# A change to a kernel

A Trainium2 kernel in raw Bass. Each change is traced through the code before it is run; then its result is given, and at the end why.

## The inputs

The reference program's inputs, by name, type and shape:

~~~text
x: float32 [4, 512, 512]
fside_BxSx1_0: float32 [4, 512, 1]
cond_2048: float32 [4, 512]
L0_ffn_gate_w: float32 [64, 512]
L0_ffn_w_gate: float32 [64, 512, 352]
L0_ffn_w_up: float32 [64, 512, 352]
L0_ffn_w_down: float32 [64, 352, 512]
L0_ffn_sh_gate: float32 [704, 512]
L0_ffn_sh_up: float32 [704, 512]
L0_ffn_sh_down: float32 [512, 704]
L1_cond_b: float32 [512]
L1_ffn_W1: float32 [7, 512, 512]
L1_ffn_Wg: float32 [7, 512, 512]
L1_ffn_W2: float32 [7, 512, 512]
L1_ffn_Ws1: float32 [512, 512]
L1_ffn_Wsg: float32 [512, 512]
L1_ffn_Ws2: float32 [512, 512]
L1_ffn_gate_w: float32 [512, 7]
L1_ffn_gate_b: float32 [7]
L1_ffn_biases: float32 [7]
~~~

## The kernel

This version passes the check below. Parts that the changes do not touch are left out, as marked.

~~~python
from contextlib import ExitStack
import concourse.bass as bass
from concourse import mybir
ALU = mybir.AluOpType
ACT = mybir.ActivationFunctionType
AX = mybir.AxisListType.X
F32, F32R, BF16 = mybir.dt.float32, mybir.dt.float32r, mybir.dt.bfloat16
I32, U32 = mybir.dt.int32, mybir.dt.uint32
P = 128
B, S, D = 4, 512, 512
T = B * S
TB = S // P
TT = T // P
DC = D // P
KEEP = 5120
E0, K0, F0, CAP = 64, 6, 352, 128
HALVES = 2
F0C = [(0, 128), (128, 128), (256, 96)]
E1, K1 = 7, 3
# ... lines 20 to 26 left out
COARSE, FINE = 1152, 896
# ... lines 28 to 35 left out
class Chain:
    def __init__(self, eng, sem):
        self.eng, self.sem, self.n, self.i, self.per = eng, sem, 0, None, 0
    def did(self, ins):
        ins.then_inc(self.sem, 1)
        self.n += 1
        return self.n
    def at(self, n):
        return n if self.i is None else self.i * self.per + n
    def wait(self, n=None):
        self.eng.wait_ge(self.sem, self.at(self.n if n is None else n))
# ... lines 47 to 52 left out
def build(nc, x, fside, cond, gate0, w_gate, w_up, w_down, sh_in, sh_down, conv_b, w_res,
          gate1, gate1_b, biases, c_f32, c_i32, out):
    with ExitStack() as ctx:
        def sb(name, shape, dt=F32, till=ctx):
            return till.enter_context(nc.sbuf_tensor(name, shape, dt))
        def sem(name):
            return ctx.enter_context(nc.semaphore(name))
        def dram(name, shape, dt=F32):
            return nc.dram_tensor(name, shape, dt, kind="Internal").ap()
        mask_rows = dram("mask_rows", (T + P, D), BF16)
        acc0 = dram("acc0", (T + P, D))
        y_rows = dram("y_rows", (T + P, D))
        slots0 = dram("slots0", (P * E0, 2))
        slots1 = dram("slots1", (P * COLS1, 2))
        SLOT = 3 * DC * D
        misc = sb("misc", [P, 9000])
# ... lines 69 to 71 left out
        early = ctx.enter_context(ExitStack())
# ... lines 73 to 75 left out
        PS = [ctx.enter_context(nc.psum_tensor(f"ps{i}", [P, 512], F32)) for i in range(8)]
        ident, ones, tri = cf[:, CF_ID:CF_ID + P], cf[:, CF_ONE:CF_ONE + P], cf[:, CF_TRI:CF_TRI + P]
        identb, trib, onesb = (cb[:, c:c + P] for c in (CF_ID, CF_TRI, CF_ONE))
        def take(region, at, words, dt=F32):
            v = region[:, at:at + words]
            return v if dt == F32 else v.bitcast(dt)
# ... lines 82 to 109 left out
        MZ = 110 + COLS1 * 2
        zeros = take(misc, MZ, D)
        M2 = MZ + D + 20
        assert MZ == 336
        x_t = x.rearrange("(t p) d -> p t d", p=P)
        x_in = [sem(f"x_in{b}") for b in range(B)]
        const_in, side_in, shw_in, init_out = sem("const_in"), sem("side_in"), sem("shw_in"), sem("init_out")
        empty_ready, cand_ready, counted_a, halved = sem("empty_ready"), sem("cand_ready"), sem("counted_a"), sem("halved")
        max_ready, exp_ready, scored, diag_set = sem("max_ready"), sem("exp_ready"), sem("scored"), sem("diag_set")
        counted, totalled, split = sem("counted"), sem("totalled"), sem("split")
        dve_did = sem("dve_did")
        with nc.Block() as block:
            @block.sync
            def _(sp):
# ... lines 124 to 132 left out
                for h in range(HALVES):
                    sp.dma_start(sh_dw[:, 3 * h:3 * h + 2, :],
                                 sh_down[h * F0:h * F0 + 256, :].rearrange("(c p) n -> p c n", p=P)).then_inc(shw_in, 16)
                    sp.dma_start(sh_dw[0:96, 3 * h + 2, :], sh_down[h * F0 + 256:(h + 1) * F0, :]).then_inc(shw_in, 16)
# ... lines 137 to 143 left out
                sp.dma_start(mask_rows[T:T + P, :], zeros[:, 0:D // 2].bitcast(BF16)).then_inc(init_out, 16)
# ... lines 145 to 148 left out
            def _(dve):
# ... lines 150 to 177 left out
                def count(b, i, coarse):
                    if later(i, b):
                        dve.wait_ge(counted, 4 * i + b)
                    own_, at, n = (val16, cand16, COARSE) if coarse else (val, candf, FINE)
# ... lines 182 to 244 left out
            def _(act):
# ... lines 246 to 251 left out
                for b in range(B):
                    c = slice(b * TB * S, (b + 1) * TB * S)
                    act.wait_ge(diag_set, b + 1)
                    act.copy(val16[:, c], upper[:, c]).then_inc(halved, 1)
# ... lines 256 to 276 left out
            def _(pool):
# ... lines 278 to 285 left out
                pool.tensor_tensor(sh_lo, sh_w, sh_hi, ALU.subtract).then_inc(split, 1)
            @block.tensor
            def _(pe):
# ... lines 289 to 306 left out
        xT = mask_cols
# ... lines 308 to 339 left out
        (g_ready, sil_ready, u_ready, gu_ready, t_ready, ht_ready, d_ready, o_ready, tie_in, tie_ready, mask_ready,
         xt_ready, xtn_ready, xt_moved, log_ready, lm_ready, exp_done, sel_ready, pos_ready, scat_ready, scat_done,
         mask_out, pool_step, dve_step, dve2) = (sem(n) for n in names.split())
        o_out = [sem(f"o_out{i}") for i in range(2)]
        xr_in = [sem(f"xr_in{i}") for i in range(2)]
        gate_ps, up_ps, t_ps, d_ps, xt_ps, tie_ps, log_ps, pos_ps = PS
# ... lines 346 to 350 left out
        with nc.Block() as block:
            @block.sync
            def _(sp):
# ... lines 354 to 377 left out
            def _(pool):
# ... lines 379 to 387 left out
            def _(act):
                def copy_x(b, t):
                    act.wait_ge(xt_ready, b * TB + t + 1)
                    act.copy(xTn[:, t * DC * P:(t + 1) * DC * P], xt_psb).then_inc(xtn_ready, 1)
# ... lines 392 to 395 left out
                def item(b, m):
                    n = b * ITEMS + m
                    act.wait_ge(g_ready, n + 1)
                    if later(b, m):
                        act.wait_ge(gu_ready, n)
                    act.activation(sil, gate_ps[:, 0:F0], ACT.Silu).then_inc(sil_ready, 1)
                def copy_h(b, m):
                    act.wait_ge(t_ready, b * ITEMS + m + 1)
                    act.copy(hT[:, 0:2, :], t_ps[:, 0:256].rearrange("p (c n) -> p c n", c=2))
                    act.copy(hT[0:96, 2, :], t_ps[0:96, 256:384]).then_inc(ht_ready, 1)
                def batch(b, more):
                    act.wait_ge(xtn_ready, TB * (b + 1))
                    act.wait_ge(log_ready, b + 1)
                    if later(b):
                        act.wait_ge(u_ready, b * ITEMS)
                    act.copy(xT[:, :], xTn).then_inc(xt_moved, 1)
# ... lines 412 to 431 left out
            def _(dve):
# ... lines 433 to 442 left out
                def tie_counts():
# ... lines 444 to 451 left out
                    dve.tensor_tensor(rcex[:, 4:5], gecnt, rcex[:, 4:5], ALU.subtract).then_inc(tie_in, 1)
                def make_mask(b):
# ... lines 454 to 466 left out
                    dve.tensor_tensor(mask, ge, eq, ALU.subtract).then_inc(mask_ready, 1)
                def best(b):
# ... lines 469 to 477 left out
                    dve.tensor_tensor(lm, log_ps[:, 0:TB * E0].rearrange("p (t e) -> p t e", e=E0),
                                      largest.broadcast_to([P, TB, E0]), ALU.subtract).then_inc(lm_ready, 1)
                    dve.tensor_tensor(td, top, largest.broadcast_to([P, TB, 8]), ALU.subtract).then_inc(lm_ready, 1)
# ... lines 481 to 504 left out
                def place(b):
# ... lines 506 to 508 left out
                    own.did(dve.tensor_tensor(prod.rearrange("p (t k e) -> p t k e", k=K0, e=E0),
                                              oh.rearrange("p (t k e) -> p t k e", k=K0, e=E0),
                                              pos.unsqueeze(2).broadcast_to([P, TB, K0, E0]), ALU.mult))
                    own.wait()
                    own.did(dve.tensor_tensor(carry, carry, seltot, ALU.add))
                    own.did(dve.tensor_reduce(posk, prod.rearrange("p (j e) -> p j e", e=E0), AX, ALU.add))
                    own.wait()
                    own.did(dve.tensor_scalar(over, posk, float(CAP), OUT_OF_BOUNDS, ALU.is_ge, ALU.mult))
                    own.did(dve.scalar_tensor_tensor(posk, posk, float(E0), idxf, ALU.mult, ALU.add))
                    own.wait()
                    dve.tensor_tensor(dest, posk, over, ALU.add).then_inc(scat_ready, 1)
                def item(b, m):
                    n = b * ITEMS + m
                    dve.wait_ge(u_ready, n + 1)
                    dve.wait_ge(sil_ready, n + 1)
                    dve.tensor_tensor(gu, sil, up_ps[:, 0:F0], ALU.mult).then_inc(gu_ready, 1)
# ... lines 525 to 531 left out
                def batch(b, more):
                    nxt = b + 1
                    for m in range(ITEMS):
# ... lines 535 to 539 left out
                        if m == 0:
                            at_value(nxt)
# ... lines 542 to 547 left out
                        elif m == 2:
                            make_mask(nxt)
                        elif m == 6:
                            best(nxt)
                            one_hot(nxt)
                    residual(b, TB - 1)
                    if more:
                        weights(nxt)
                        place(nxt)
# ... lines 557 to 567 left out
                with dve.Fori(1, B - 1) as i:
# ... lines 569 to 574 left out
            def _(pe):
# ... lines 576 to 579 left out
                def turn(b, t):
# ... lines 581 to 583 left out
                    for c in range(DC):
                        mm = pe.transpose(xt_psb[:, c * P:(c + 1) * P], mask[:, t * S + c:(t + 1) * S:DC], identb)
                    mm.then_inc(xt_ready, 1)
                def logits(b):
                    pe.wait_ge(xtn_ready, TB * (b + 1))
                    for t in range(TB):
                        for c in range(DC):
                            mm = pe.matmul(log_ps[:, t * E0:(t + 1) * E0], xTn[:, (t * DC + c) * P:(t * DC + c + 1) * P],
                                           gate0_w[:, c, :], start=c == 0, stop=c == DC - 1)
                    mm.then_inc(log_ready, 1)
                def positions(b):
                    pe.wait_ge(sel_ready, b + 1)
                    for t in range(TB):
                        to = pos_ps[:, t * E0:(t + 1) * E0]
# ... lines 598 to 600 left out
                        mm = pe.matmul(to, onesb, carry, start=False, stop=True)
                    mm.then_inc(pos_ready, 1)
                def product(m, bank, column):
                    for c in range(DC):
                        for part in (sh_hi, sh_lo):
                            mm = pe.matmul(bank[:, 0:F0], xT[:, (m // 2 * DC + c) * P:(m // 2 * DC + c + 1) * P],
                                           part[:, c, column:column + F0], start=c == 0 and part is sh_hi,
                                           stop=c == DC - 1 and part is sh_lo)
                    return mm
                def gate(b, m):
                    if later(b, m):
                        pe.wait_ge(sil_ready, b * ITEMS + m)
                    product(m, gate_ps, (m % 2) * 2 * F0).then_inc(g_ready, 1)
                def up(b, m):
                    if later(b, m):
                        pe.wait_ge(gu_ready, b * ITEMS + m)
                    product(m, up_ps, (m % 2) * 2 * F0 + F0).then_inc(u_ready, 1)
                def turn_h(b, m):
# ... lines 619 to 622 left out
                    for c, (f, k) in enumerate(F0C):
                        mm = pe.transpose(t_ps[0:k, c * P:(c + 1) * P], gu[:, f:f + k], ident)
                    mm.then_inc(t_ready, 1)
                def down(b, m):
# ... lines 627 to 630 left out
                    for c, (f, k) in enumerate(F0C):
                        mm = pe.matmul(d_ps[:, :], hT[0:k, c, :], sh_dw[0:k, 3 * (m % 2) + c, :],
                                       start=m % 2 == 0 and c == 0, stop=m % 2 == 1 and c == 2)
                    if m % 2:
                        mm.then_inc(d_ready, 1)
# ... lines 636 to 657 left out
                    turn(0, t)
                logits(0)
                positions(0)
                batch(0, True)
                with pe.Fori(1, B - 1) as i:
# ... lines 663 to 678 stand in the diff
            idx_get = [take(misc, table_at + 2 * cols + i, 1, I32) for i in range(2)]
            idx_add = [take(misc, table_at + 2 * cols + 2 + i, 1, I32) for i in range(2)]
            gate_ps, up_ps, h_ps, d_ps, x_ps = PS[0:5]
            x_psv = x_ps[:, 0:rw] if row_dt == F32 else x_ps[:, 0:rw].bitcast(BF16)
            idm = ident if row_dt == F32 else identb
            def sm(n):
                return sem(f"{name}_{n}")
            table_in, pool_did, pool_step = sm("table_in"), sm("pool_did"), sm("pool_step")
            rows_in = [sm(f"rows_in{i}") for i in range(2)]
            add_done = [sm(f"add_done{i}") for i in range(2)]
            x_turned, x_copied, g_ready, sil_ready = sm("x_turned"), sm("x_copied"), sm("g_ready"), sm("sil_ready")
            u_ready, gu_ready, h_turned, h_copied = sm("u_ready"), sm("gu_ready"), sm("h_turned"), sm("h_copied")
# ... lines 691 to 696 stand in the diff
                    self.first = early and u == 0
            def fixed(n):
                return Tile(n, n % 2, n // 2, n < 2)
            def inside(j, k, ahead=0):
                o = 1 + k + ahead
                return Tile(2 * j + o, o % 2, j + o // 2)
            PAIRS = (items - 2) // 2
            def pipeline(eng, slot):
                slot(None, fixed(0), fixed(1))
                for n in (1, 2):
                    slot(fixed(n - 1), fixed(n), fixed(n + 1))
                with eng.Fori(1, PAIRS) as j:
                    for k in range(2):
                        slot(inside(j, k, -1), inside(j, k), inside(j, k, 1))
                slot(fixed(items - 2), fixed(items - 1), None)
            with nc.Block() as block:
                @block.sync
                def _(sp):
                    if loads:
                        sp.dma_start(table, slots.rearrange("(p c) w -> p (c w)", p=P)).then_inc(table_in, 16)
                        sp.wait_ge(table_in, 16)
                        (dg, du, dd), (bg, bu, bd), beside = loads
                        def in_load(t, dst, src, free, arrived):
                            if not t.early:
                                sp.wait_ge(free, t.n - 1)
                            sp.dma_start(dst[t.u], src[bass.ds(t.n, 1)].rearrange("e (p c) f -> p (e c f)", p=P)).then_inc(arrived[t.u], 16)
                        def down_load(t):
                            if not t.early:
                                sp.wait_ge(d_ready, t.n - 1)
                            sp.dma_start(bd[t.u][:, 0:2 * D].rearrange("p (c n) -> p c n", c=2),
                                         dd[bass.ds(t.n, 1), 0:2 * P, :].rearrange("e (c p) n -> p (e c) n", p=P)).then_inc(wd_in[t.u], 16)
# ... lines 728 to 743 stand in the diff
                                slot(j, 0)
                                if piece:
                                    piece(sp, j)
                                slot(j, 1)
                        slot(PAIRS - 1, 0)
                        down_load(fixed(items - 1))
                        sp.wait_ge(beside_in, 16 * PIECES)
                @block.gpsimd
                def _(pool):
                    own = Chain(pool, pool_did)
                    def column(t):
                        if tile_cols is None:
                            return t.n * 2
                        return pool.value_load(tile_cols[0][0:1, bass.ds(t.n, 1)], min_val=0, max_val=cols - 1) * 2
                    def gather(t):
                        if not t.early:
                            pool.wait_ge(rows_in[t.u], t.h * 16)
                        own.did(pool.tensor_copy(idx_get[t.u], table[:, bass.ds(column(t), 1)].bitcast(I32)))
                        own.wait()
                        if not t.early:
                            pool.wait_ge(x_turned, t.n - 1)
                        pool.sem_inc(pool_step, 1)
                        pool.indirect_dma_start(xrow[t.u], None, rows, bass.IndirectOffsetOnAxis(idx_get[t.u].bitcast(U32), 0)
                                                ).then_inc(rows_in[t.u], 16)
                    def add(t):
                        if not t.first:
                            pool.wait_ge(add_done[1 - t.u], (t.h + t.u) * 16)
                        own.did(pool.tensor_copy(idx_add[t.u], table[:, bass.ds(column(t), 1)].bitcast(I32)))
# ... lines 772 to 774 left out
                        pool.indirect_dma_start(acc, bass.IndirectOffsetOnAxis(idx_add[t.u].bitcast(U32), 0), ob[t.u], None,
                                                compute_op=ALU.add).then_inc(add_done[t.u], 16)
                    if loads:
                        pool.wait_ge(table_in, 16)
                    for n in range(3):
                        gather(fixed(n))
                    for n in range(2):
                        gather(fixed(n + 3))
                        add(fixed(n))
                    with pool.Fori(1, PAIRS - 1) as j:
# ... lines 785 to 788 left out
                        own.end(PAIRS - 2)
                    gather(fixed(items - 1))
                    add(fixed(items - 4))
                    add(fixed(items - 3))
                    add(fixed(items - 2))
                    add(fixed(items - 1))
# ... lines 795 to 797 left out
                def _(act):
                    def silu(t):
                        act.wait_ge(g_ready, t.n + 1)
                        if not t.first:
                            act.wait_ge(gu_ready, t.n)
                        act.activation(sil[:, 0:F], gate_ps[:, 0:F], ACT.Silu).then_inc(sil_ready, 1)
                    def scale(t):
                        if not t.early:
                            act.wait_ge(add_done[t.u], t.h * 16)
                        col = t.n * 2 if tile_cols is None else act.value_load(
# ... lines 808 to 817 stand in the diff
                    scale(fixed(items - 1))
                @block.vector
                def _(dve):
                    def copy_h(t):
                        dve.wait_ge(h_turned, t.n + 1)
                        full = [c for c, (_, k) in enumerate(chunks) if k == P]
                        mm = dve.tensor_copy(hT[:, 0:len(full), :].rearrange("p c n -> p (c n)"), h_ps[:, 0:len(full) * P])
                        for c, (_, k) in enumerate(chunks):
                            if k < P:
                                dve.tensor_copy(hT[0:k, c, :], h_ps[0:k, c * P:(c + 1) * P]).then_inc(h_copied, 1)
                                mm.then_inc(h_copied, 1)
                                return
                        mm.then_inc(h_copied, 2)
                    def product(t):
                        dve.wait_ge(sil_ready, t.n + 1)
                        dve.wait_ge(u_ready, t.n + 1)
                        dve.tensor_tensor(gu[:, 0:F], sil[:, 0:F], up_ps[:, 0:F], ALU.mult).then_inc(gu_ready, 1)
                    def copy_x(t):
                        dve.wait_ge(x_turned, t.n + 1)
# ... lines 837 to 849 stand in the diff
                def _(pe):
                    def turn_x(t):
                        pe.wait_ge(rows_in[t.u], 16 * (t.h + 1))
                        if not t.first:
                            pe.wait_ge(x_copied, t.n)
                        for c in range(DC):
                            mm = pe.transpose(x_psv[:, c * P:(c + 1) * P], xrow[t.u][:, c:D:DC], idm)
# ... lines 857 to 864 stand in the diff
                    def gate(t):
                        pe.wait_ge(x_copied, t.n + 1)
# ... lines 867 to 884 stand in the diff
                            pe.wait_ge(h_copied, 2 * t.n)
                        for c, (f, k) in enumerate(chunks):
                            src = gu[:, f:f + k] if loads else gu[:, c:F:DC]
                            mm = pe.transpose(h_ps[0:k, c * P:(c + 1) * P], src, ident)
                        mm.then_inc(h_turned, 1)
                    def down(t):
# ... lines 891 to 893 left out
                        if loads:
                            pe.wait_ge(wd_in[t.u], 32 * (t.h + 1))
                        for c, (f, k) in enumerate(chunks):
                            mm = pe.matmul(d_ps[:, :], hT[0:k, c, :], weight(t, 2, c), start=c == 0, stop=c == nch - 1)
                        mm.then_inc(d_ready, 1)
                    def slot(prev, this, nxt):
                        if not loads and isinstance(this.n, int) and this.n == 2:
                            pe.wait_ge(last_in, 16)
                        if prev:
                            find(prev)
                        find(this)
                        gate(this)
                        if prev:
                            turn_h(prev)
                        up(this)
                        if nxt:
                            turn_x(nxt)
                        if prev:
                            down(prev)
                    turn_x(fixed(0))
                    pipeline(pe, slot)
                    last = fixed(items - 1)
                    find(last)
                    turn_h(last)
                    down(last)
        PIECES = 8
# ... lines 920 to 931 stand in the diff
        x1T = [take(arena, C0 + 2048 + i * 528, DC * (P + HIST)).rearrange("p (c n) -> p c n", c=DC) for i in range(2)]
        yT = [take(arena, C0 + 3104 + i * D, D).rearrange("p (c n) -> p c n", c=DC) for i in range(2)]
        y_row = [take(arena, C0 + 4128 + i * D, D) for i in range(2)]
        sil1 = take(misc, M3, D)
# ... lines 936 to 941 left out
        gate1_w = take(misc, M4 + 20, DC * E1).rearrange("p (c e) -> p c e", c=DC)
        gb_bc = take(misc, M4 + 48, E1)
        bias_bc = take(misc, M4 + 56, E1)
# ... lines 945 to 966 left out
        M5 = 8300
        assert M4 + 584 <= M5 and M3 + 4608 <= M5
        names = ("small_in c_x_turned c_x_copied conv_done c_log_ready y_turned y_copied c_g c_sil c_u c_gu c_ht c_hc c_d c_o "
                 "c_lm c_exp c_sel c_pos c_scat c_scat_done c_dve c_step c_pstep w04_in c_act")
        (small_in, c_x_turned, c_x_copied, conv_done, c_log_ready, y_turned, y_copied, c_g, c_sil, c_u, c_gu, c_ht, c_hc,
         c_d, c_o, c_lm, c_exp, c_sel, c_pos, c_scat, c_scat_done, c_dve, c_step, c_pstep, w04_in, c_act) = (
            sem(n) for n in names.split())
        x1_in = [sem(f"x1_in{i}") for i in range(TB)]
        y_out = [sem(f"y_out{i}") for i in range(2)]
        out_out = [sem(f"out_out{i}") for i in range(2)]
        out_t = out[0:T].rearrange("(t p) d -> t p d", p=P)
        y_t = y_rows[0:T].rearrange("(t p) d -> t p d", p=P)
        ybk_ps, log1_ps, pos1_ps = PS[5:8]
        log1 = log1_ps[:, 0:TB * 8].rearrange("p (t e) -> p t e", e=8)
        def nxt_tile(b, t):
            return (b, t + 1) if t + 1 < TB else (b + 1, 0)
        with nc.Block() as block:
            @block.sync
            def _(sp):
# ... lines 986 to 990 left out
                PART = 5 * SLOT // TT
                def batch(b, more):
                    for t in range(TB):
# ... lines 994 to 998 left out
                        sp.wait_ge(c_o, n + 1)
                        sp.dma_start(out_t[n], ob1[t % 2]).then_inc(out_out[t % 2], 16)
                        if more:
                            sp.dma_start(x1[t], acc0_t[n + TB]).then_inc(x1_in[t], 16)
                        sp.dma_start(arena[:, bass.ds(n * PART, PART)], w_res[:, bass.ds(n * PART + SLOT, PART)]).then_inc(w04_in, 16)
                for t in range(TB):
                    sp.dma_start(x1[t], acc0_t[t]).then_inc(x1_in[t], 16)
                sp.wait_ge(y_copied, 1)
                sp.dma_start(y_t[0], y_row[0]).then_inc(y_out[0], 16)
                batch(0, True)
                with sp.Fori(1, B - 1) as b:
                    batch(b, True)
                batch(B - 1, False)
                for i in range(2):
# ... lines 1013 to 1016 left out
            def _(pool):
                with pool.Fori(0, B) as b:
                    pool.wait_ge(c_scat, b + 1)
                    pool.sem_inc(c_pstep, 1)
                    for j in range(TB * K1):
                        pool.indirect_dma_start(slots1, bass.IndirectOffsetOnAxis(dest1[:, j:j + 1].bitcast(U32), 0),
# ... lines 1023 to 1025 left out
            def _(act):
                def copy_x(b, t):
# ... lines 1028 to 1034 left out
                    else:
                        act.wait_ge(conv_done, n - 1)
                        act.wait_ge(c_x_copied, n)
                        act.copy(x1T[t % 2][:, :, 0:HIST], x1T[1 - t % 2][:, :, P:P + HIST]).then_inc(c_act, 1)
                    act.copy(x1T[t % 2][:, :, HIST:HIST + P], PS[4][:, :].rearrange("p (c n) -> p c n", c=DC)).then_inc(c_x_copied, 1)
                def copy_y(b, t):
# ... lines 1041 to 1044 left out
                    act.copy(y_row[t % 2], ybk_ps[:, :]).then_inc(y_copied, 1)
# ... lines 1046 to 1051 left out
                def batch(b, more):
                    for t in range(TB):
# ... lines 1054 to 1059 left out
                        if t == TB - 1:
                            act.wait_ge(c_lm, b + 1)
                            act.activation(lg1[:, :, 0:E1], lg1[:, :, 0:E1], ACT.Exp).then_inc(c_exp, 1)
# ... lines 1063 to 1065 left out
                with act.Fori(1, B - 1) as b:
# ... lines 1067 to 1069 left out
            def _(dve):
# ... lines 1071 to 1105 left out
                def scores(b):
                    dve.wait_ge(c_log_ready, TB * (b + 1))
                    own.did(dve.tensor_tensor(lg1[:, :, 0:E1], log1[:, :, 0:E1], gb_bc.unsqueeze(1).broadcast_to([P, TB, E1]), ALU.add))
                    own.wait()
                    own.did(dve.tensor_reduce(mx1, lg1[:, :, 0:E1], AX, ALU.max))
                    own.wait()
                    dve.tensor_tensor(lg1[:, :, 0:E1], lg1[:, :, 0:E1], mx1.unsqueeze(2).broadcast_to([P, TB, E1]),
                                      ALU.subtract).then_inc(c_lm, 1)
                def choose(b):
                    dve.wait_ge(c_exp, b + 1)
                    own.did(dve.tensor_reduce(mx1, lg1[:, :, 0:E1], AX, ALU.add))
# ... lines 1117 to 1119 left out
                    own.did(dve.tensor_tensor(prob[:, :, 0:E1], lg1[:, :, 0:E1], mx1.unsqueeze(2).broadcast_to([P, TB, E1]), ALU.mult))
                    own.wait()
                    own.did(dve.tensor_tensor(biased[:, :, 0:E1], prob[:, :, 0:E1], bias_bc.unsqueeze(1).broadcast_to([P, TB, E1]), ALU.add))
# ... lines 1123 to 1154 left out
                    own.did(dve.tensor_copy(pv[:, :, :, 0].bitcast(I32), ci[:, bass.ds(b * TB + CI_TOK, TB)]
# ... lines 1156 to 1203 left out
                with dve.Fori(1, B - 1) as b:
# ... lines 1205 to 1213 left out
            def _(pe):
                def turn_x(b, t):
# ... lines 1216 to 1219 left out
                    for c in range(DC):
                        mm = pe.transpose(PS[4][:, c * P:(c + 1) * P], x1[t][:, c:D:DC], ident)
                    mm.then_inc(c_x_turned, 1)
                def logits_and_rows(b, t):
# ... lines 1224 to 1227 left out
                    for c in range(DC):
                        mm = pe.matmul(log1[:, t, 0:E1], yT[t % 2][:, c, :], gate1_w[:, c, :], start=c == 0, stop=c == DC - 1)
                    mm.then_inc(c_log_ready, 1)
                    if later(b, t):
                        pe.wait_ge(y_copied, n)
                    for c in range(DC):
                        mm = pe.transpose(ybk_ps[:, c:D:DC], yT[t % 2][:, c, :], ident)
                    mm.then_inc(y_turned, 1)
                def products(b, t, m, bank, done, free):
                    n = b * TB + t
                    if later(b, t):
                        pe.wait_ge(free, n)
                    for c in range(DC):
                        mm = pe.matmul(bank[:, :], yT[t % 2][:, c, :], arena[:, 6 * SLOT + (m * DC + c) * D:6 * SLOT + (m * DC + c + 1) * D],
                                       start=c == 0, stop=c == DC - 1)
                    mm.then_inc(done, 1)
                def turn_h(b, t):
                    n = b * TB + t
                    pe.wait_ge(c_gu, n + 1)
                    if later(b, t):
                        pe.wait_ge(c_hc, n)
                    for c in range(DC):
                        mm = pe.transpose(PS[2][:, c * P:(c + 1) * P], gu1[:, c:D:DC], ident)
                    mm.then_inc(c_ht, 1)
                def down(b, t):
                    n = b * TB + t
                    pe.wait_ge(c_hc, n + 1)
                    if later(b, t):
                        pe.wait_ge(c_o, n)
                    for c in range(DC):
                        mm = pe.matmul(PS[3][:, :], hT1[:, c, :], arena[:, 6 * SLOT + (2 * DC + c) * D:6 * SLOT + (2 * DC + c + 1) * D],
                                       start=c == 0, stop=c == DC - 1)
                    mm.then_inc(c_d, 1)
                def positions(b):
                    pe.wait_ge(c_sel, b + 1)
                    for t in range(TB):
# ... lines 1264 to 1267 left out
                        mm = pe.matmul(to, onesb, carry1, start=False, stop=True)
                    mm.then_inc(c_pos, 1)
# ... lines 1270 to 1288 left out
                with pe.Fori(1, B - 1) as b:
# ... lines 1290 to 1293 left out
        n_e = take(misc, M2, 8)
        nf = take(misc, M2 + 8, 8)
        ni = take(misc, M2 + 16, 8, I32)
        tiles_e = take(misc, M2 + 24, 8)
        ends = take(misc, M2 + 32, 8)
        past = take(misc, M2 + 40, TILES1 * E1).rearrange("p (j e) -> p j e", e=E1)
        past_n = take(misc, M2 + 420, TILES1 * E1).rearrange("p (j e) -> p j e", e=E1)
# ... lines 1301 to 1305 left out
        w56_in, table1_in, l_pe, l_dve = sem("w56_in"), sem("table1_in"), sem("l_pe"), sem("l_dve")
        with nc.Block() as block:
            @block.sync
            def _(sp):
                sp.dma_start(take(misc, M6, 2 * COLS1), slots1.rearrange("(p c) w -> p (c w)", p=P)).then_inc(table1_in, 16)
                sp.dma_start(arena[:, 5 * SLOT:7 * SLOT], w_res[:, 6 * SLOT:8 * SLOT]).then_inc(w56_in, 16)
                sp.wait_ge(table1_in, 16)
            @block.tensor
            def _(pe):
                pe.matmul(PS[7][:, 0:8], onesb, carry1, start=True, stop=True).then_inc(l_pe, 1)
            @block.vector
            def _(dve):
# ... lines 1318 to 1327 left out
                for e in range(1, E1):
                    step(dve.tensor_tensor(ends[:, e:e + 1], ends[:, e - 1:e], tiles_e[:, e:e + 1], ALU.add))
                step(dve.tensor_tensor(past, cf[:, CF_J:CF_J + TILES1].unsqueeze(2).broadcast_to([P, TILES1, E1]),
                                       ends[:, 0:E1].unsqueeze(1).broadcast_to([P, TILES1, E1]), ALU.is_ge))
                step(dve.tensor_tensor(past_n, past, tiles_e[:, 0:E1].unsqueeze(1).broadcast_to([P, TILES1, E1]), ALU.mult))
                step(dve.tensor_reduce(tile_e, past, AX, ALU.add))
                step(dve.tensor_reduce(tile_b, past_n, AX, ALU.add))
                step(dve.tensor_tensor(tile_b, cf[:, CF_J:CF_J + TILES1], tile_b, ALU.subtract))
                step(dve.scalar_tensor_tensor(tile_b, tile_e, float(TT), tile_b, ALU.mult, ALU.add))
                step(dve.tensor_scalar(column_i, tile_b, float(BINS), None, ALU.min))
                step(dve.tensor_scalar(expert_i, tile_e, float(E1 - 1), None, ALU.min))
        expert_stage("e1", TILES1, D, [(0, P)] * DC, F32, y_rows, slots1, COLS1, out, M3, M6, None,
                     (column_i, expert_i), w56_in)
def layout(inputs):
# ... lines 1342 to 1349 left out
    cf[:, CF_I64:CF_I64 + E0] = np.arange(E0)
# ... lines 1351 to 1358 left out
    experts = [[w[e] for w in routed] for e in range(E1)]
    experts.insert(0, [g["L1_ffn_Ws1"], g["L1_ffn_Wsg"], g["L1_ffn_Ws2"]])
    w_res = np.concatenate([w.reshape(P, DC * D) for e in experts for w in e], 1)
    return {
        "x": g["x"].reshape(T, D), "fside": g["fside_BxSx1_0"].reshape(TT, P).T, "cond": g["cond_2048"],
        "gate0": g["L0_ffn_gate_w"].T, "w_gate": g["L0_ffn_w_gate"], "w_up": g["L0_ffn_w_up"],
        "w_down": g["L0_ffn_w_down"],
        "sh_in": np.concatenate([sg[:, :F0], su[:, :F0], sg[:, F0:], su[:, F0:]], 1),
        "sh_down": g["L0_ffn_sh_down"].T, "conv_b": g["L1_cond_b"], "w_res": w_res,
# ... lines 1368 to 1370 left out
def kernel(**inputs):
# ... lines 1372 to 1376 left out
    args = {n: nc.dram_tensor(f"in_{n}", a.shape, mybir.dt.from_np(a.dtype), kind="ExternalInput").ap()
# ... lines 1378 to 1382 left out
~~~

## The check

Each version is built for the chip and then run in the instruction-level simulator with its race detector on. The run must end, and the outputs must be finite and agree with the reference within bounds. A version can fail by a data race, a semaphore race, a deadlock, NaN or inf, wrong values, a read of memory that it has not written, or a refusal by the build. The simulator fills memory that was never written with NaN and refuses most reads of bytes that still belong to an earlier tile.

## Change 1, to the kernel above

~~~diff
--- before.py
+++ after.py
@@ -663,16 +663,23 @@
                     batch(i, True)
                 batch(B - 1, False)
         early.close()
-        arena = sb("arena", [P, E1 * SLOT])
+        middle = ctx.enter_context(ExitStack())
+        PART0 = DC * F0
+        space0 = sb("space0", [P, 6 * SLOT - 8 * PART0 - 2 * D], till=middle)
+        parts0 = sb("parts0", [P, 8 * PART0], F32R, till=middle)
+        rows0 = sb("rows0", [P, 2 * D], F32R, till=middle)
+        shared1 = sb("shared1", [P, SLOT], till=middle)
         def expert_stage(name, items, F, chunks, row_dt, rows, slots, cols, acc, region, table_at, loads, tile_cols=None, last_in=None):
             nch = len(chunks)
             rw = D // 2 if row_dt == BF16 else D
             at = [region]
             def buf(words, dt=F32):
                 at[0] += words
-                return take(arena if loads else misc, at[0] - words, words, dt)
+                return take(space0 if loads else misc, at[0] - words, words, dt)
             xrow = [buf(rw, row_dt) for _ in range(2)]
-            xT = [buf(D).rearrange("p (c n) -> p c n", c=DC) for _ in range(2)]
+            xT = [(rows0[:, i * D:(i + 1) * D] if loads else buf(D)).rearrange("p (c n) -> p c n", c=DC) for i in range(2)]
+            parts = [[[parts0[:, (4 * u + 2 * m + k) * DC * F0:(4 * u + 2 * m + k + 1) * DC * F0] for k in range(2)]
+                      for m in range(2)] for u in range(2)] if loads else None
             sil, gu, hT = buf(512), buf(512), buf(512).rearrange("p (c n) -> p c n", c=4)
             ob = [buf(D) for _ in range(2)]
             table = take(misc, table_at, 2 * cols)
@@ -691,6 +698,7 @@
             d_ready, o_ready = sm("d_ready"), sm("o_ready")
             if loads:
                 wg_in, wu_in, wd_in = ([sm(f"w{k}_in{i}") for i in range(2)] for k in "gud")
+                rounded, left = [sm("g_rounded"), sm("u_rounded")], [sm("g_left"), sm("u_left")]
             class Tile:
                 def __init__(self, n, u, h, early=False):
                     self.n, self.u, self.h, self.early = n, u, h, early
@@ -728,16 +736,16 @@
                             sp.dma_start(bd[t.u][0:F - 2 * P, 2 * D:3 * D],
                                          dd[bass.ds(t.n, 1), 2 * P:F, :].rearrange("e p n -> p (e n)")).then_inc(wd_in[t.u], 16)
                         for n in range(2):
-                            in_load(fixed(n), bg, dg, g_ready, wg_in)
-                            in_load(fixed(n), bu, du, u_ready, wu_in)
+                            in_load(fixed(n), bg, dg, left[0], wg_in)
+                            in_load(fixed(n), bu, du, left[1], wu_in)
                         down_load(fixed(0))
-                        in_load(fixed(2), bg, dg, g_ready, wg_in)
-                        in_load(fixed(2), bu, du, u_ready, wu_in)
+                        in_load(fixed(2), bg, dg, left[0], wg_in)
+                        in_load(fixed(2), bu, du, left[1], wu_in)
                         down_load(fixed(1))
                         def slot(j, k):
                             t = inside(j, k, 2)
-                            in_load(t, bg, dg, g_ready, wg_in)
-                            in_load(t, bu, du, u_ready, wu_in)
+                            in_load(t, bg, dg, left[0], wg_in)
+                            in_load(t, bu, du, left[1], wu_in)
                             down_load(inside(j, k, 1))
                         for j0, j1, piece in beside:
                             with sp.Fori(j0, j1) as j:
@@ -808,10 +816,22 @@
                             tile_cols[0][0:1, bass.ds(t.n, 1)], min_val=0, max_val=cols - 1) * 2
                         act.wait_ge(d_ready, t.n + 1)
                         act.activation(ob[t.u], d_ps[:, :], ACT.Copy, scale=table[:, bass.ds(col + 1, 1)]).then_inc(o_ready, 1)
+                    def round_off(t, m):
+                        act.wait_ge((wg_in, wu_in)[m][t.u], 16 * (t.h + 1))
+                        if not t.early:
+                            act.wait_ge((g_ready, u_ready)[m], t.n - 1)
+                        act.copy(parts[t.u][m][0], loads[1][m][t.u]).then_inc(rounded[m], 1)
                     def slot(prev, this, nxt):
+                        if loads and nxt:
+                            round_off(nxt, 0)
                         silu(this)
+                        if loads and nxt:
+                            round_off(nxt, 1)
                         if prev:
                             scale(prev)
+                    if loads:
+                        for m in range(2):
+                            round_off(fixed(0), m)
                     if loads:
                         act.wait_ge(table_in, 16)
                     pipeline(act, slot)
@@ -837,13 +857,23 @@
                         if not t.early:
                             dve.wait_ge(u_ready, t.n - 1)
                         dve.tensor_copy(xT[t.u].rearrange("p c n -> p (c n)"), x_psv).then_inc(x_copied, 1)
+                    def leave(t, m):
+                        dve.wait_ge(rounded[m], t.n + 1)
+                        dve.tensor_tensor(parts[t.u][m][1], loads[1][m][t.u], parts[t.u][m][0], ALU.subtract).then_inc(left[m], 1)
                     def slot(prev, this, nxt):
                         if prev:
                             copy_h(prev)
+                        if loads and nxt:
+                            leave(nxt, 0)
                         product(this)
                         if nxt:
                             copy_x(nxt)
+                        if loads and nxt:
+                            leave(nxt, 1)
                     copy_x(fixed(0))
+                    if loads:
+                        for m in range(2):
+                            leave(fixed(0), m)
                     pipeline(dve, slot)
                     copy_h(fixed(items - 1))
                 @block.tensor
@@ -857,8 +887,15 @@
                         mm.then_inc(x_turned, 1)
                     def weight(t, m, c):
                         if loads:
-                            return loads[1][m][t.u][:, c * F:(c + 1) * F] if m < 2 else loads[1][m][t.u][0:chunks[c][1], c * D:(c + 1) * D]
+                            return loads[1][m][t.u][0:chunks[c][1], c * D:(c + 1) * D]
                         return arena[:, bass.ds(t.at + (m * DC * D + c * D), D)]
+                    def rows_by(t, m, bank):
+                        for c in range(DC):
+                            of = [part[:, c * F:(c + 1) * F] for part in parts[t.u][m]] if loads else [weight(t, m, c)]
+                            for k, w in enumerate(of):
+                                mm = pe.matmul(bank[:, 0:F], xT[t.u][:, c, :], w, start=c + k == 0,
+                                               stop=c == DC - 1 and k == len(of) - 1)
+                        return mm
                     def find(t):
                         if not loads:
                             t.at = pe.value_load(tile_cols[1][0:1, bass.ds(t.n, 1)], min_val=0, max_val=E1 - 1) * SLOT
@@ -867,18 +904,14 @@
                         if not t.first:
                             pe.wait_ge(sil_ready, t.n)
                         if loads:
-                            pe.wait_ge(wg_in[t.u], 16 * (t.h + 1))
-                        for c in range(DC):
-                            mm = pe.matmul(gate_ps[:, 0:F], xT[t.u][:, c, :], weight(t, 0, c), start=c == 0, stop=c == DC - 1)
-                        mm.then_inc(g_ready, 1)
+                            pe.wait_ge(left[0], t.n + 1)
+                        rows_by(t, 0, gate_ps).then_inc(g_ready, 1)
                     def up(t):
                         if not t.first:
                             pe.wait_ge(gu_ready, t.n)
                         if loads:
-                            pe.wait_ge(wu_in[t.u], 16 * (t.h + 1))
-                        for c in range(DC):
-                            mm = pe.matmul(up_ps[:, 0:F], xT[t.u][:, c, :], weight(t, 1, c), start=c == 0, stop=c == DC - 1)
-                        mm.then_inc(u_ready, 1)
+                            pe.wait_ge(left[1], t.n + 1)
+                        rows_by(t, 1, up_ps).then_inc(u_ready, 1)
                     def turn_h(t):
                         pe.wait_ge(gu_ready, t.n + 1)
                         if not t.first:
@@ -920,12 +953,14 @@
         PIECE = SLOT // PIECES
         beside_in = sem("beside_in")
         def piece(sp, j):
-            sp.dma_start(arena[:, bass.ds(j * PIECE + 6 * SLOT, PIECE)], w_res[:, bass.ds(j * PIECE, PIECE)]).then_inc(beside_in, 16)
-        wbuf = [[take(arena, 3 * SLOT + u * 4352 + o, w) for u in range(2)] for o, w in ((0, 1408), (1408, 1408), (2816, 1536))]
-        assert 3 * SLOT + 2 * 4352 <= 5 * SLOT
+            sp.dma_start(shared1[:, bass.ds(j * PIECE, PIECE)], w_res[:, bass.ds(j * PIECE, PIECE)]).then_inc(beside_in, 16)
+        wbuf = [[take(space0, u * 4352 + o, w) for u in range(2)] for o, w in ((0, 1408), (1408, 1408), (2816, 1536))]
+        assert parts0.shape[1] + rows0.shape[1] + space0.shape[1] == 6 * SLOT
         NP0 = (E0 - 2) // 2
-        expert_stage("e0", E0, F0, F0C, BF16, mask_rows, slots0, E0, acc0, 5 * SLOT, M2,
+        expert_stage("e0", E0, F0, F0C, BF16, mask_rows, slots0, E0, acc0, 2 * 4352, M2,
                      ((w_gate, w_up, w_down), wbuf, ((0, PIECES, piece), (PIECES, NP0 - 1, None))))
+        middle.close()
+        arena = sb("arena", [P, E1 * SLOT])
         C0 = 5 * SLOT
         x1 = [take(arena, C0 + i * D, D) for i in range(TB)]
         HIST = 3
~~~

### Trace

1. Hunks in order.
 - Hunk 1: `arena` is no longer allocated after `early.close()`. Four tensors on an ExitStack `middle` replace it: `space0`, `parts0` (F32R), `rows0` (F32R), `shared1`. `buf` takes from `space0` in stage e0, `xT` moves to `rows0`, and `parts` is new.
 - Hunk 2: semaphores `rounded` and `left`.
 - Hunk 3: the weight loads of e0 wait on `left` instead of `g_ready` and `u_ready`.
 - Hunk 4: ACT `round_off`.
 - Hunk 5: DVE `leave`.
 - Hunks 6 and 7: PE `rows_by` runs two matmuls per chunk in e0, and its waits become `left`.
 - Hunk 8: pieces go to `shared1`, `wbuf` to `space0`, then `middle.close()` and a new `arena`.

2. Sizes. SLOT = 3*4*512 = 6144 words and PART0 = 4*352 = 1408. `space0` is 36864 - 11264 - 1024 = 24576 words, `parts0` 11264, `rows0` 1024, `shared1` 6144. The sum is 43008 = 7*SLOT, exactly the old arena, so there is no growth. Inside `space0`, `wbuf` ends at 8704. From there come xrow 2*256, sil, gu and hT at 512 each, and ob 1024, ending at 11776 of 24576. In bounds.

3. Are the new operands legal? `act.copy(parts[t.u][m][0], loads[1][m][t.u])` has [P, 1408] on both sides, SBUF to SBUF. `leave` is a tensor_tensor with two SBUF inputs, both starting at partition 0, so the Trainium skill's hazard with different quadrants does not arise. `rows_by` uses F32R on both sides, 352 columns in one bank, with start only at c + k == 0 and stop only at c = 3, k = 1. That is one accumulation group of eight matmuls. In e1 `loads` is None, so `of` is the single arena slice and `xT` is F32 as before. `weight` keeps only index 2 for e0, which is all that `down` asks for.

4. Numerically, x is a bf16 mask turned and copied into F32R, and the weight is split into a rounded part and a remainder. The sum in PSUM is at least as good as one rounded product. The shared-expert path uses the same form with `sh_hi` and `sh_lo`. No wrong value follows here.

5. First trips of the pipeline. ACT runs round_off(0,0) and (0,1), each on 16 of its load semaphore, giving rounded = 1 each. DVE runs copy_x(0), leave(0,0), leave(0,1), giving left = 1 each. PE gate(0) wants x_copied 1 and left[0] 1. up(0) wants left[1] 1.
 In slot 0, ACT does round_off(1,0), silu(0), round_off(1,1). DVE does leave(1,0), product(0), copy_x(1), leave(1,1). PE then does turn_x(1).
 In slot 1, gate(1) wants left[0] 2, which is met; up(1) wants left[1] 2, from the tail of DVE slot 0. Nothing in that tail needs PE slot 1.

6. Can SP lock with ACT? in_load(2) waits left >= 1 on each side, met by leave(0,0) and leave(0,1). round_off(2,0) in ACT slot 1 waits wg_in[0] at 32 and g_ready at 1. After down_load(1), SP issues in_load(3), which waits left >= 2, then down_load(2), which waits d_ready 1. down(0) in PE slot 1 waits for item 0's chain and the first down load, and comes behind gate(1), up(1) and turn_x(2), which need neither in_load(3) nor down_load(2). No cycle.
 Middle trip, n = 30: in_load(30) waits left 29, that is leave(28), done in slot 27; round_off(30,0) runs in slot 29. Consistent.
 Last: `slot(PAIRS - 1, 0)` with PAIRS 31 loads n = 63, which waits left 62. The last pipeline slot has nxt None, so both counters end at 64.

7. Is a buffer overwritten while still read? bg[u] is read by round_off(n) and leave(n). leave(n) waits rounded >= n+1, so left >= n+1 covers both, and in_load(n+2) waits exactly that. parts[u][m][0] is rewritten after `act.wait_ge((g_ready, u_ready)[m], t.n - 1)`, which is gate(n-2) or up(n-2) finished. parts[u][m][1] is rewritten after rounded, which was raised after that same wait. `rows0` half u is rewritten after u_ready >= n-1; up follows gate on PE, and matmuls complete in program order. The order holds in each case.

8. Load semaphores: wg_in[u] has one DMA in flight at a time, since the next is issued only after its data was consumed, so 16*(h+1) cannot be met by a mixture. `left` is raised only by DVE and `rounded` only by ACT. No semaphore race.

9. Now the moved names. e0's `piece` writes `shared1[:, bass.ds(j * PIECE, PIECE)]`, for j 0 to 7 with PIECE 768, covering all 6144 words. `sp.wait_ge(beside_in, 16 * PIECES)` ends the load. Then `middle.close()` frees `shared1`, and `arena = sb("arena", [P, E1 * SLOT])` is a new tensor. Who reads the shared weights? Stage C reads `arena[:, 6 * SLOT + (m * DC + c) * D:...]` in `products`, and `arena[:, 6 * SLOT + (2 * DC + c) * D:...]` in `down`.

10. Who writes arena words 36864 to 43007 under that name before those reads? The printed DMA of stage C starts at `n * PART` with PART = 5*6144/16 = 1920, and at n = 15 ends at 30720 = 5*SLOT. The C0 buffers x1, x1T, yT and y_row lie in 5*SLOT and end at 30720 + 5152 = 35872. The w56 load of 5*SLOT to 7*SLOT belongs to a later block. So no printed write through `arena` reaches slot 6. Before the change, `piece` itself wrote `arena` at 6*SLOT.

11. Could address coincidence close it? The three tensors before `shared1` sum to 6*SLOT, and the new assert pins that sum, so the design intends the released bytes to be inherited. The bytes probably do coincide. Yet they belong to the closed tensor `shared1`, and the check refuses most reads of bytes that still belong to an earlier tile. If the addresses did not coincide, the read would meet other or unwritten data instead. Neither case makes the read good under the stated rule.

12. Weighing: the e0 pipeline closes on space, legality, order and counts. The remaining fault is certain on every schedule: the first `products` matmul of stage C reads slot 6 of `arena`, whose only writer was the released `shared1`. The forecast is a refused read there. The doubt left is whether the ownership rule tracks a raw tensor reallocated onto the same addresses; if it does not, the version should pass.

Verdict before the run: it reads memory that it has not written, or goes out of bounds (chance of passing: 27 in 100).

### Result

The version read memory that it had not written, or went out of bounds.

~~~text
RuntimeError: Attempt to read data for sbuf tensor arena (id: 17) accessed memory that's potentially conflicting with
  - shared1 (line 57, 
~~~

## Trying a fix

Steps 9 to 12 found this fault. The message, cut after "line 57,", names `arena` (id: 17) as read and `shared1` as conflicting: slot 6 was filled only by `piece`. One repair is to write `arena[:, 6 * SLOT:7 * SLOT]` itself and order the reads in `products` and `down` after it.

~~~diff
--- before.py
+++ after.py
@@ -669,5 +669,4 @@
         parts0 = sb("parts0", [P, 8 * PART0], F32R, till=middle)
         rows0 = sb("rows0", [P, 2 * D], F32R, till=middle)
-        shared1 = sb("shared1", [P, SLOT], till=middle)
         def expert_stage(name, items, F, chunks, row_dt, rows, slots, cols, acc, region, table_at, loads, tile_cols=None, last_in=None):
             nch = len(chunks)
@@ -756,5 +755,4 @@
                         slot(PAIRS - 1, 0)
                         down_load(fixed(items - 1))
-                        sp.wait_ge(beside_in, 16 * PIECES)
                 @block.gpsimd
                 def _(pool):
@@ -950,14 +948,10 @@
                     turn_h(last)
                     down(last)
-        PIECES = 8
-        PIECE = SLOT // PIECES
-        beside_in = sem("beside_in")
-        def piece(sp, j):
-            sp.dma_start(shared1[:, bass.ds(j * PIECE, PIECE)], w_res[:, bass.ds(j * PIECE, PIECE)]).then_inc(beside_in, 16)
+        shared_in = sem("shared_in")
         wbuf = [[take(space0, u * 4352 + o, w) for u in range(2)] for o, w in ((0, 1408), (1408, 1408), (2816, 1536))]
         assert parts0.shape[1] + rows0.shape[1] + space0.shape[1] == 6 * SLOT
         NP0 = (E0 - 2) // 2
         expert_stage("e0", E0, F0, F0C, BF16, mask_rows, slots0, E0, acc0, 2 * 4352, M2,
-                     ((w_gate, w_up, w_down), wbuf, ((0, PIECES, piece), (PIECES, NP0 - 1, None))))
+                     ((w_gate, w_up, w_down), wbuf, ((0, NP0 - 1, None),)))
         middle.close()
         arena = sb("arena", [P, E1 * SLOT])
@@ -1039,4 +1033,5 @@
                 for t in range(TB):
                     sp.dma_start(x1[t], acc0_t[t]).then_inc(x1_in[t], 16)
+                sp.dma_start(arena[:, 6 * SLOT:7 * SLOT], w_res[:, 0:SLOT]).then_inc(shared_in, 16)
                 sp.wait_ge(y_copied, 1)
                 sp.dma_start(y_t[0], y_row[0]).then_inc(y_out[0], 16)
@@ -1270,4 +1265,5 @@
                     mm.then_inc(y_turned, 1)
                 def products(b, t, m, bank, done, free):
+                    pe.wait_ge(shared_in, 16)
                     n = b * TB + t
                     if later(b, t):
~~~

The load writes slot 6 through `arena` with the same 6144 words of `w_res`, and `products` waits for all 16 increments; `down` follows through `c_gu` and `c_hc`. The copy in `shared1` has no reader left, so it goes, with its wait. Space peaks at 7 slots as before, and the e0 load loop still runs j from 0 to 29. The remaining risk is a second fault in the new F32R or left-out code that the first one hid. Chance of passing: 84 in 100.

The patched version passed the check.

The run confirms that slot 6, written through `arena` behind a wait, satisfies the check; it was not run on a chip. The patch cures the fault for the check. It gives up the overlap of this load with e0: `shared1` and `piece` go, and one 6144-word load moves to stage C. The wait in `products` is needed only before its first call; its repeats are met at once. No run tested the deletions alone.

## Why change 1 failed

The deciding rule is the stated check: most reads of bytes that still belong to an earlier tensor are refused, this one included, even where the new tensor covers the same words. Before the change one `arena`, allocated ahead of stage e0 and held until `build` ends, was both written by `piece` and read in stage C, so the bytes had one owner.

A chip (not run) would likely read the right weights: SP waits for all pieces at the end of its part of e0, and the offsets match if both allocations start at one address. That address is not printed.

On a chip. Only the checker objects to this; by the code and the pages no harm to the result on a chip follows (not run).

The trace in hindsight. The forecast was right. Step 10 decided it: it asked who writes arena words 36864 to 43007 and found no printed write through `arena`. Steps 9, 10 and 12 hold. Step 10 rests on printed writes, with stage C partly left out; the patched version, which adds that write and passes, bears it out.

Step 12 left open whether the ownership rule follows a raw tensor reallocated onto old addresses, and the run settles that it does. Its choice of the first `products` matmul stays likely, since the message names no instruction. The patched version leaves the `rounded` and `left` waits that steps 5 to 8 cleared as they were, and it passes with them.

To carry over. When one long-lived buffer is split into scoped tensors, follow each value that must outlive the scope: under this checker, keep the value in a tensor that outlives the scope, or give the later tensor placed over the same bytes its own write before its first read, even if the addresses match.
